# A change to a kernel

A Trainium2 kernel in raw Bass. Each change is traced through the code before it is run; then its result is given, and at the end why.

## The inputs

From the reference program:

~~~python
kernel_name = 'mk_conv_attn_hybrid_d4_conv_nhwc256_r4_d57b45'
~~~

The reference program's inputs, by name, type and shape:

~~~text
x: float32 [32, 16, 16, 64]
L0_conv_Wq: float32 [64, 64]
L0_conv_bq: float32 [64]
L0_conv_Wk: float32 [64, 64]
L0_conv_bk: float32 [64]
L0_conv_Wv: float32 [64, 64]
L0_conv_bv: float32 [64]
L0_conv_Wo: float32 [64, 64]
L0_conv_bo: float32 [64]
L0_conv_logit_scale: float32 [8, 1, 1]
L0_conv_cpb_w1: float32 [128, 2]
L0_conv_cpb_b1: float32 [128]
L0_conv_cpb_w2: float32 [8, 128]
L1_conv_Wr: float32 [64, 16]
L1_conv_br: float32 [16]
L1_conv_gamma: float32 [16]
L1_conv_beta: float32 [16]
L1_conv_mean: float32 [16]
L1_conv_var: float32 [16]
L1_conv_Ws: float32 [16, 144]
L1_conv_bs: float32 [144]
L1_conv_Wi: float32 [64, 64]
L1_conv_bi: float32 [64]
L2_attn_W_qkv: float32 [64, 192]
L2_attn_b_qkv: float32 [192]
L2_attn_W_out: float32 [64, 64]
L2_attn_b_out: float32 [64]
L2_ffn_Wr: float32 [64, 8]
L2_ffn_br: float32 [8]
L2_ffn_W1: float32 [8, 64, 128]
L2_ffn_b1: float32 [8, 128]
L2_ffn_W2: float32 [8, 128, 64]
L2_ffn_b2: float32 [8, 64]
L2_ffn_gamma: float32 [64]
L2_ffn_beta: float32 [64]
L3_attn_w_norm1: float32 [64]
L3_attn_w_qkv: float32 [64, 192]
L3_attn_w_out: float32 [64, 64]
L3_attn_b_out: float32 [64]
L3_attn_w_norm2: float32 [64]
L3_ffn_router_w: float32 [8, 64]
L3_ffn_w1: float32 [8, 682, 64]
L3_ffn_w2: float32 [8, 64, 682]
L3_ffn_w3: float32 [8, 682, 64]
~~~

## The kernel

This version passes the check below. Parts that the changes do not touch are left out, as marked.

~~~python
import concourse.bass as bass
# ... lines 2 to 8 stand in the diff
STOP_AFTER = 5
B, HH, WW, C = 32, 16, 16, 64
HALF = B // 2
N = HH * WW
P = 2 * C
COLS = HALF * N
CHUNK = 512
NCH = COLS // CHUNK
WS, SS, HEADS, DH = 8, 4, 8, 8
WT = WS * WS
NWIN = N // WT
PAIRS = COLS // WT
HP = HEADS // 2
VW = 34
RR, KK, PH = 16, 9, HH + 2
# ... lines 24 to 32 stand in the diff
        + [f"w2c{h}" for h in range(HEADS)] + [f"b1_{e}" for e in range(E)]
        + [f"b2_{e}" for e in range(E)] + [f"brr{k}" for k in range(2 * E)]
        + [f"rank{e}" for e in range(E)])
M = {n: i for i, n in enumerate(MATS)}
V = {n: i for i, n in enumerate(VECS)}
STEPS = {
# ... lines 39 to 65 left out
    "l3_vector": [("a4", 8), ("n4", 8), ("k4_neg", 8), ("v4_kept", 8), ("q4_neg", 8),
                  ("o4", 8), ("h4", 8), ("x5_part", 8), ("m4", 8), ("x5_ready", 8), ("a5", 8)],
# ... lines 68 to 70 left out
for _group, _steps in STEPS.items():
    _base = 0
    for _step, _n in _steps:
# ... lines 74 to 80 stand in the diff
        sems = {}
        def S(step):
            name = PLACE.get(step, (step, 0))[0]
            if name not in sems:
                sems[name] = nc.alloc_semaphore(name)
            return sems[name]
        def when(step, n):
            return S(step), PLACE.get(step, (step, 0))[1] + n
        X = sb("X", [P, COLS])
        A = sb("A", [P, COLS])
        T1 = sb("T1", [P, COLS])
        T2 = sb("T2", [P, COLS])
        T34 = sb("T34", [P, 2 * COLS])
        T3, T4 = T34[:, 0:COLS], T34[:, COLS:2 * COLS]
# ... lines 95 to 102 stand in the diff
        small = sb("small", [P, 1024])
        bank = [ctx.enter_context(nc.psum_tensor(f"bank{i}", [P, CHUNK], F32)) for i in range(NCH)]
        def mat(name):
            return mats[:, M[name], :]
        def vec(name, n=1):
            return vecs[:, V[name]:V[name] + n]
        def ch(t, c, p0=0, p1=P):
            return t[p0:p1, c * CHUNK:(c + 1) * CHUNK]
# ... lines 111 to 123 left out
        stage = sb("stage", [P, 4608])
# ... lines 125 to 129 left out
        PT = [stage[:, 3584 + s * 512:4096 + s * 512] for s in range(2)]
# ... lines 131 to 191 left out
        def ln_tensor(pe, t, src, ready, val, left=None):
# ... lines 193 to 252 left out
        def reused(eng, name, n, per=1):
            if not isinstance(n, int) or n >= 2:
                eng.wait_ge(*when(name, (n - 1) * per))
        def steps2(eng, f, last):
            for k in range(2):
                f(k, k)
            with eng.Fori(1, HALF // 2) as b:
                for p in range(2):
                    f(b * 2 + p, p)
            for k in range(HALF, HALF + last):
                f(k, k % 2)
# ... lines 264 to 269 stand in the diff
                nc.vector.tensor_copy(ch(X, c), ch(X, c)).then_inc(S("final"), 1)
        route = sb("route", [HALF, 512])
        lg, lc, ld, wk, o1, o2 = (route[:, 16 * i:16 * i + 16] for i in range(6))
        lg3, wk3, o13, o23 = (v.rearrange("p (h e) -> p h e", e=E) for v in (lg, wk, o1, o2))
        s2a, s2b, s2f = route[:, 96:98], route[:, 98:100], route[:, 100:102]
# ... lines 275 to 290 stand in the diff
        block = ctx.enter_context(nc.Block())
        @block.sync
        def _(sp):
            sp.dma_start(T1[:, :], xw_d).then_inc(S("loaded_xw"), 16)
            sp.dma_start(mats[:, :, :], mats_d).then_inc(S("loaded_mats"), 16)
            sp.dma_start(vecs[:, :], vecs_d).then_inc(S("loaded_vecs"), 16)
            sp.dma_start(T2[0:2, :], feats_d).then_inc(S("loaded_feats"), 16)
            sp.dma_start(cw1, cw1_d).then_inc(S("loaded_feats"), 16)
            sp.dma_start(wmask, wmask_d).then_inc(S("loaded_wmask"), 16)
            sp.dma_start(X[:, :], xi_d).then_inc(S("loaded_xi"), 16)
            sp.wait_ge(*when("l0_obd", PAIRS))
            sp.wait_ge(*when("l0_pv", PAIRS))
            sp.dma_start(taps, taps_d).then_inc(S("loaded_taps"), 16)
            sp.dma_start(wexp, wexp_d).then_inc(S("loaded_taps"), 16)
            sp.wait_ge(*when("loaded_taps", 32))
            sp.dma_start(up2[:, :, :, :], w1l2_d).then_inc(S("loaded_l2"), 16)
# ... lines 307 to 319 stand in the diff
            sp.wait_ge(*when("stored", 16 * NCH))
        @block.gpsimd
        def _(pool):
            nc.gpsimd.memset(big[:, 0:PAIRS * HP * VW], 0.0).then_inc(S("vx_zero"), 1)
            def stage_keys(k, w):
# ... lines 325 to 327 left out
                pool.wait_ge(*when("q_norm", (NCH if not isinstance(n, int) else n // NWIN // 2 + 1)))
                pool.wait_ge(*when("k_norm", (NCH if not isinstance(n, int) else n // NWIN // 2 + 1)))
# ... lines 330 to 341 left out
            nc.gpsimd.memset(big[:, 0:HALF * PH * PH], 0.0).then_inc(S("pad_zero"), 1)
# ... lines 343 to 346 left out
            def gate_w2(k, p):
# ... lines 348 to 350 left out
                if not isinstance(b, int) or b >= 2:
                    pool.wait_ge(*when("down3", E * (b - 1)))
                for h in range(2):
                    nc.gpsimd.tensor_tensor(
                        W2G[p][:, 512 * h:512 * h + 512].rearrange("p (e c) -> p e c", e=E), w2l2[:, :, :],
# ... lines 356 to 367 stand in the diff
            for j in range(2):
                nc.vector.tensor_copy(VX[:, :, 32 + j], vec(f"par{j}").broadcast_to([P, PAIRS * HP])) \
# ... lines 370 to 372 left out
            bz = ch(T3, 1)
            nc.vector.tensor_scalar(bz, ch(T3, 0), 1.0, None, ALU.add).then_inc(S("bias_v"), 1)
            dve.wait_ge(*when("bias_v", 1))
            nc.vector.reciprocal(ch(T3, 2), bz).then_inc(S("bias_v"), 1)
# ... lines 377 to 455 left out
            for wy, iy, r, nr in runs:
                for wx, ix, q, nq in runs:
                    xv = Xi[:, :, r:r + nr, q:q + nq]
# ... lines 459 to 463 left out
                    nc.vector.tensor_copy(ch(X, c), ch(X, c)).then_inc(S("final"), 1)
# ... lines 465 to 566 left out
            def link(instruction):
                links[0] += 1
                instruction.then_inc(S("link"), 1)
                dve.wait_ge(*when("link", links[0]))
# ... lines 571 to 681 left out
            for c in range(NCH):
                dve.wait_ge(*when("z4", c + 1))
                dve.wait_ge(*when("num4", c + 1))
                nc.vector.tensor_tensor(ch(T1, c), bank[4 + c % 4][:, :], ch(T3, c), ALU.mult).then_inc(S("o4"), 1)
# ... lines 686 to 689 left out
            for c in range(NCH):
                dve.wait_ge(*when("h4", c + 1))
                nc.vector.tensor_tensor(ch(X, c), ch(X, c), ch(T4, c), ALU.add).then_inc(S("x5_part"), 1)
# ... lines 693 to 696 left out
            for c in range(NCH):
                dve.wait_ge(*when("m4", c + 1))
                nc.vector.tensor_tensor(ch(X, c), ch(X, c), ch(T4, c), ALU.add).then_inc(S("x5_ready"), 1)
            if stop == 4:
                finish(dve, "x5_ready")
# ... lines 702 to 760 stand in the diff
            for c in range(2 * NCH):
                act.wait_ge(*when("bias_hid", c + 1))
                nc.scalar.activation(ch(T34, c), bank[c % NCH][:, :], ACT.Relu, bias=vec("cb1")) \
                    .then_inc(S("bias_relu"), 1)
            act.wait_ge(*when("bias_z", 1))
            nc.scalar.activation(ch(T3, 0), bank[0][:, :], ACT.Exp, scale=-1.0).then_inc(S("bias_exp"), 1)
            act.wait_ge(*when("lsc", 1))
            nc.scalar.activation(qscale, lsc, ACT.Exp).then_inc(S("qscale"), 1)
            gn_scalar(act, "g0")
            for t, T in (("q", T1), ("k", T2)):
                for c in range(NCH):
# ... lines 772 to 774 left out
                    nc.scalar.activation(ch(T3, c), ch(T, c), ACT.Square).then_inc(S(t + "_sq"), 1)
                for c in range(NCH):
                    act.wait_ge(*when(t + "_clip", c + 1))
                    nc.scalar.activation(ch(T3, c), ch(T3, c), ACT.Sqrt).then_inc(S(t + "_len"), 1)
# ... lines 779 to 873 left out
            for t, T in (("k", T3), ("q", T2)):
                for c in range(NCH):
                    act.wait_ge(*when(t + "4_neg", c + 1))
                    nc.scalar.activation(ch(T, c), ch(T, c), ACT.Exp).then_inc(S(t + "4_exp"), 1)
            for c in range(NCH):
                act.wait_ge(*when("den4", c + 1))
                nc.scalar.activation(ch(T3, c), bank[c % 4][:, :], ACT.Ln, bias=vec("eps6")).then_inc(S("z4_ln"), 1)
                act.wait_ge(*when("z4_ln", c + 1))
                nc.scalar.activation(ch(T3, c), ch(T3, c), ACT.Exp, scale=-1.0).then_inc(S("z4"), 1)
            rms_scalar(act, "m4", T4, "h4", "eps6")
            if stop == 4:
# ... lines 885 to 908 stand in the diff
            pe.wait_ge(*when("loaded_vecs", 16))
            pe.wait_ge(*when("loaded_feats", 32))
            for c in range(2 * NCH):
                if c >= NCH:
                    pe.wait_ge(*when("bias_relu", c - NCH + 1))
                keys = T2[0:2, c * 4 * WT:(c + 1) * 4 * WT].rearrange("p (k q) -> p k q", k=4)
# ... lines 915 to 917 left out
            for key in range(WT):
                mm = nc.tensor.matmul(bank[0][:, key * HEADS:(key + 1) * HEADS],
                                      T34[:, key * 128:(key + 1) * 128],
                                      vec("w2c0", HEADS), start=True, stop=True)
            mm.then_inc(S("bias_z"), 1)
# ... lines 923 to 938 left out
            for g in range(PAIRS // 4):
# ... lines 940 to 943 left out
                for i in range(4):
                    n = 4 * g + i
                    for x in range(2):
                        mm = nc.tensor.matmul(
# ... lines 948 to 951 left out
            def attention(k, w):
# ... lines 953 to 958 left out
                if n is not None:
                    pe.wait_ge(*when("l0_exp", n + 1))
                    reused(pe, "l0_pt", n)
                    for g in range(HP):
                        mm = nc.tensor.transpose(bank[2 + s][:, g * 128:(g + 1) * 128],
# ... lines 964 to 966 left out
                if n is not None:
                    pe.wait_ge(*when("l0_pt", n + 1))
                    reused(pe, "l0_obd", n)
                    for g in range(HP):
                        mm = nc.tensor.matmul(bank[4 + s][:, g * VW:(g + 1) * VW], PT[s][:, g * 128:(g + 1) * 128],
# ... lines 972 to 1028 left out
            for c in range(NCH):
                for j in range(4):
                    mm = nc.tensor.matmul(bank[c][:, j * 128:(j + 1) * 128],
# ... lines 1032 to 1034 left out
            for c in range(NCH):
                pe.wait_ge(*when("k2_biased", c + 1))
                for j in range(4):
                    mm = nc.tensor.matmul(bank[c][:, j * 128:(j + 1) * 128],
# ... lines 1039 to 1057 left out
                nc.tensor.matmul(bank[c % 4][:, :], mat("sum"), ch(T2, c), start=True, stop=True) \
# ... lines 1059 to 1062 left out
                nc.tensor.matmul(bank[4 + c % 4][:, :], mat("sum"), ch(T4, c), start=True, stop=True) \
# ... lines 1064 to 1075 left out
            for c in range(NCH):
                pe.wait_ge(*when("q2_ready", c + 1))
                for i in range(2):
# ... lines 1079 to 1081 left out
                    mm = nc.tensor.matmul(bank[c][:, i * N:(i + 1) * N], KVS[:, b, :], T2[:, b * N:(b + 1) * N],
# ... lines 1083 to 1093 left out
            nc.tensor.matmul(bank[0][0:HALF, 0:16], xmean, mat("rt3")[:, 0:16], start=True, stop=True) \
                .then_inc(S("r3_logits"), 1)
            pe.wait_ge(*when("r3_rw", 1))
            nc.tensor.matmul(bank[1][0:HALF, 0:16], vec("one")[0:HALF, :].broadcast_to([HALF, HALF]), lc,
                             start=True, stop=True).then_inc(S("r3_load"), 1)
            pe.wait_ge(*when("r3_diag", 1))
            nc.tensor.matmul(bank[2][:, 0:256], vec("one")[0:HALF, :].broadcast_to([HALF, 128]), gdiag,
                             start=True, stop=True).then_inc(S("r3_gates"), 1)
            pe.wait_ge(*when("gates2", 1))
            pe.wait_ge(*when("loaded_l2", 32))
            def down3(u, e, p):
                pe.wait_ge(*when("hid3", u + 1))
                for h in range(2):
                    mm = nc.tensor.matmul(bank[4 + p][64 * h:64 * h + 64, 0:N],
                                          W2G[p][:, 512 * h + C * e:512 * h + C * e + C],
                                          HID[e % 4][:, N * h:N * h + N], start=(e == 0), stop=(e == E - 1),
                                          skip_group_check=True)
                mm.then_inc(S("down3"), 1)
            def experts(k, p):
                b, done = at2(k, 0), at2(k, 1)
                for e in range(E):
                    if b is not None:
# ... lines 1116 to 1118 left out
                        for h in range(2):
                            mm = nc.tensor.matmul(bank[e % 4][:, N * h:N * h + N], up2[:, h, e, :],
# ... lines 1121 to 1138 left out
            for c in range(NCH):
                pe.wait_ge(*when("n4", c + 1))
                for j in range(4):
                    mm = nc.tensor.matmul(bank[c][:, j * 128:(j + 1) * 128],
# ... lines 1143 to 1145 left out
            for c in range(NCH):
                pe.wait_ge(*when("k4_elu", c + 1))
                for j in range(4):
                    mm = nc.tensor.matmul(bank[c][:, j * 128:(j + 1) * 128],
# ... lines 1150 to 1153 left out
            for b in range(HALF):
                for j in range(2):
                    tile = slice((2 * b + j) * 128, (2 * b + j + 1) * 128)
                    mm = nc.tensor.matmul(bank[b // 4][:, (b % 4) * 128:(b % 4 + 1) * 128], T3[:, tile], T4[:, tile],
                                          start=(j == 0), stop=(j == 1))
                mm.then_inc(S("kv4"), 1)
            for b in range(HALF):
                for j in range(2):
                    mm = nc.tensor.matmul(bank[4][:, b:b + 1], T3[:, (2 * b + j) * 128:(2 * b + j + 1) * 128],
# ... lines 1163 to 1167 left out
                nc.tensor.matmul(bank[c][:, :], mat("wq4"), ch(T1, c), start=True, stop=True) \
# ... lines 1169 to 1171 left out
            for c in range(NCH):
                if c >= 4:
                    pe.wait_ge(*when("z4", c - 3))
                    pe.wait_ge(*when("o4", c - 3))
                for t, W, k in (("den4", KSS, 0), ("num4", KVS, 4)):
                    for i in range(2):
                        b = 2 * c + i
                        mm = nc.tensor.matmul(bank[k + c % 4][:, i * N:(i + 1) * N], W[:, b, :],
                                              T2[:, b * N:(b + 1) * N], start=True, stop=True)
                    mm.then_inc(S(t), 1)
            pe.wait_ge(*when("o4", NCH))
            for c in range(NCH):
                nc.tensor.matmul(bank[c][:, :], mat("wo4"), ch(T1, c), start=True, stop=True) \
# ... lines 1185 to 1188 left out
            ln_tensor(pe, "a5", X, "x5_ready", lambda c: c + 1)
            pe.wait_ge(*when("a5", NCH))
            for j in range(TILES):
# ... lines 1192 to 1237 stand in the diff
    m[:a, :b] = w
    m[64:64 + a, b:2 * b] = w
    return m
def constants():
    eye = np.eye(128, dtype=np.float32)
    same = np.kron(np.eye(2), np.ones((64, 64))).astype(np.float32)
    pair = np.kron(np.eye(64), np.ones((2, 2))).astype(np.float32) / 2
    head = np.kron(np.eye(16), np.ones((8, 8))).astype(np.float32)
    stack = np.zeros((128, 128), np.float32)
    stack[:, 0:64] = np.concatenate([np.eye(64)] * 2, 0)
    par = (np.arange(32) // 8) % 2
# ... lines 1249 to 1255 stand in the diff
    tbl = tbl / (ws - 1) * 8.0
    tbl = np.sign(tbl) * np.log2(np.abs(tbl) + 1.0) / np.log2(8.0)
    tbl = tbl.reshape(-1, 2).astype(np.float32)
    c = np.stack(np.meshgrid(np.arange(ws), np.arange(ws), indexing="ij")).reshape(2, -1)
# ... lines 1260 to 1281 left out
def kernel(x, **w):
# ... lines 1283 to 1286 left out
    mats, feats, wmask, taps, widx = constants()
# ... lines 1288 to 1333 left out
    for h in range(2):
        for t in range(KK):
# ... lines 1336 to 1338 left out
    up2 = np.zeros((128, 2, E, FH), np.float32)
    for h in range(2):
# ... lines 1341 to 1347 stand in the diff
            up[64 * h:64 * h + 64, :, :w[key].shape[1]] = w[key].transpose(2, 0, 1)
        arr[name] = up
    down = np.zeros((E, hid, C), np.float32)
    down[:, :w["L3_ffn_w2"].shape[2]] = w["L3_ffn_w2"].transpose(0, 2, 1)
    arr["w2l3"] = np.ascontiguousarray(down.reshape(E, NHB, HB, C).transpose(2, 0, 1, 3))
    nc = _bacc.Bacc("TRN2", target_bir_lowering=False, num_devices=1)
    args, arrays = [], {}
    for name in _INS:
        a = arr[name]
# ... lines 1357 to 1363 stand in the diff
~~~

## The check

Each version is built for the chip and then run in the instruction-level simulator with its race detector on. The run must end, and the outputs must be finite and agree with the reference within bounds. A version can fail by a data race, a semaphore race, a deadlock, NaN or inf, wrong values, a read of memory that it has not written, or a refusal by the build. The simulator fills memory that was never written with NaN and refuses most reads of bytes that still belong to an earlier tile. The race detector takes semaphore waits and drains, with what follows from them, as order. Queue order serves between TensorE's matmuls and transposes, except in the row-tile case below; on another engine it does not order a compute instruction's write after an earlier compute instruction's read, whatever the distance. It also counts as data races, when nothing orders them, two engines on one PSUM bank and 32-partition quadrant, reads included; two matmuls from different row tiles of one tiling mode into one bank and quadrant; and two Pool instructions in which different Q7 cores both read or both write the same 16 partitions, the cores being counted from each operand's start partition. A wait on an engine's compute instruction covers its earlier compute instructions. Most reads of SBUF or PSUM bytes last written under another tensor's name are refused, padding included.

## Change 1, to the kernel above

~~~diff
--- before.py
+++ after.py
@@ -2,7 +2,8 @@
 from concourse import mybir
 from contextlib import ExitStack
 import numpy as np
-F32 = mybir.dt.float32
+F32, F16 = mybir.dt.float32, mybir.dt.float16
+I32, U32 = mybir.dt.int32, mybir.dt.uint32
 ALU = mybir.AluOpType
 ACT = mybir.ActivationFunctionType
 AX = mybir.AxisListType.X
@@ -24,9 +25,12 @@
 E, FH = 8, 128
 HB, NHB = 114, 6
 TILES = COLS // 128
+HID3 = HB * NHB
+SLOTS = 256
+NT = (2 * COLS + E * (SLOTS - 1)) // SLOTS
 MATS = ["ident", "mean", "centre", "pair", "head", "sum", "stack",
         "wq0", "wk0", "wv0", "wo0", "wi1", "wr1", "wq2t", "wk2t", "wv2", "wo2",
-        "wq4", "wk4", "wv4", "wo4", "rt3", "rt5"]
+        "wq4", "wk4", "wv4", "wo4", "rt3", "rt5", "before", "iota"]
 VECS = (["bq0", "bk0", "bv0", "bo0", "ls0", "bi1", "br1", "ga1", "be1", "mu1", "va1",
          "bq2", "bk2", "bv2", "bo2", "ga3", "be3", "n14", "bo4", "n24", "cb1",
          "eps6", "eps5", "eps3", "tiny", "ln20", "ln16", "guard", "one", "par0", "par1", "half0", "half1"]
@@ -74,7 +78,7 @@
         PLACE[_step] = _group, _base
         _base += _n
 def network(nc, xw_d, xi_d, mats_d, vecs_d, feats_d, cw1_d, wmask_d, taps_d, wexp_d,
-            w1l2_d, w2l2_d, w1l3_d, w3l3_d, w2l3_d, out_d, stop):
+            w1l2_d, w2l2_d, w1l3_d, w3l3_d, w2l3_d, out_d, slots_d, results_d, stop):
     with ExitStack() as ctx:
         def sb(name, shape):
             return ctx.enter_context(nc.sbuf_tensor(name, shape, F32))
@@ -95,8 +99,12 @@
         big = sb("big", [P, 11264])
         KVS = sb("KVS", [P, HALF, 128])
         KSS = sb("KSS", [P, HALF, 128])
-        up2 = sb("up2", [P, 2, E, FH])
-        w2l2 = sb("w2l2", [FH, E, C])
+        l2w = sb("l2w", [P, 2 * E * FH + 2 * E * C])
+        up2 = l2w[:, 0:2 * E * FH].rearrange("p (h e n) -> p h e n", h=2, e=E)
+        w2l2 = l2w[:, 2 * E * FH:2 * E * FH + E * C].rearrange("p (e c) -> p e c", e=E)
+        index = ctx.enter_context(nc.sbuf_tensor("index", [P, 2, 2 * TILES], U32))
+        ident16 = ctx.enter_context(nc.sbuf_tensor("ident16", [P, 128], F16))
+        expert = ctx.enter_context(nc.sbuf_tensor("expert", [1, 2, NT], I32))
         rows = sb("rows", [P, 2, 128])
         mats = sb("mats", [P, len(MATS), 128])
         vecs = sb("vecs", [P, len(VECS)])
@@ -264,6 +272,14 @@
         def at2(k, lag):
             n = k - lag
             return n if not isinstance(k, int) or 0 <= n < HALF else None
+        def steps3(eng, f):
+            for r in range(3):
+                f(0, r)
+            with eng.Fori(1, 2 * NT // 3) as b:
+                for r in range(3):
+                    f(b, r)
+        def later(n, k):
+            return not isinstance(n, int) or n >= k
         def finish(dve, ready):
             dve.wait_ge(*when(ready, NCH))
             for c in range(NCH):
@@ -275,16 +291,30 @@
         gdiag = route[:, 256:512]
         lg5, wk5, o15, o25 = (ch(T1, i).rearrange("p (n e) -> p n e", e=E) for i in range(4))
         s5a, s5b, s5f = (T1[:, 2048 + 64 * i:2112 + 64 * i] for i in range(3))
-        gates5 = ch(T1, 0)
-        up1w = big[:, 0:E * HB * NHB].rearrange("p (e n) -> p e n", e=E)
-        up3w = big[:, E * HB * NHB:2 * E * HB * NHB].rearrange("p (e n) -> p e n", e=E)
-        downw = T3[0:HB, 0:E * NHB * C].rearrange("p (e k n) -> p e k n", e=E, k=NHB)
-        XM = [T4[:, CHUNK * i:CHUNK * i + CHUNK] for i in range(2)]
-        GC = T4[:, 3072:3136]
-        G5 = [T4[:, 1024 + CHUNK * i:1536 + CHUNK * i] for i in range(2)]
-        Y5 = [T4[:, 2048 + CHUNK * i:2560 + CHUNK * i] for i in range(2)]
-        S5 = [stage[0:HB, 512 * i:512 * i + 512] for i in range(2)]
-        H5 = [stage[0:HB, 1024 + 512 * i:1536 + 512 * i] for i in range(2)]
+        sel5, tot5, pre5a, pre5b, pos5, prod5 = (ch(T3, i) for i in range(6))
+        nt5, end5, end5b, start5 = (T3[:, 3072 + 16 * i:3088 + 16 * i] for i in range(4))
+        slot5 = T3[:, 3200:3328]
+        cmp5 = T3[0:1, 3328:3328 + 2 * NT * E]
+        exp5 = T3[0:1, 4000:4000 + 2 * NT]
+        big16 = big[:, :].bitcast(F16)
+        ups = big16[:, 0:E * 4 * HID3].rearrange("p (e v n) -> p e v n", e=E, v=4)
+        downs = l2w[:, :].bitcast(F16)[0:HB, 0:E * NHB * 2 * C].rearrange("p (n) -> p n")
+        w2v = downs.rearrange("p (e k v c) -> p e k v c", e=E, k=NHB, v=2)
+        WS5 = [stage[:, HID3 * i:HID3 * i + HID3] for i in range(2)]
+        zeros5 = stage[:, 2560:4608]
+        rows5 = T2[:, :].bitcast(F16)
+        rows5v = rows5.rearrange("p (j h v) -> p j h v", h=2, v=128)
+        xtok = T4.rearrange("p (j h c) -> p j h c", h=2, c=C)
+        G5 = [t.rearrange("p (j k c) -> p j k c", k=2, c=C) for t in (A[:, :], X[:, :])]
+        s16 = stage[:, :].bitcast(F16)
+        XS = [s16[:, 256 * i:256 * i + 256].rearrange("p (i v) -> p i v", v=128) for i in range(3)]
+        XT = [s16[:, 768 + 256 * i:1024 + 256 * i] for i in range(3)]
+        HI5 = [s16[0:HB, 1536 + 256 * i:1792 + 256 * i] for i in range(3)]
+        LO5 = [s16[0:HB, 2304 + 256 * i:2560 + 256 * i] for i in range(3)]
+        S5 = [stage[0:HB, 1536 + 256 * i:1792 + 256 * i] for i in range(3)]
+        H5 = [stage[0:HB, 2304 + 256 * i:2560 + 256 * i] for i in range(3)]
+        Y5 = [stage[:, 3072 + 128 * i:3200 + 128 * i].rearrange("p (i c) -> p i c", c=C) for i in range(3)]
+        M5 = stage[:, 3456:3968].rearrange("p (j k c) -> p j k c", k=2, c=C)
         HID = [stage[:, 512 * i:512 * i + 512] for i in range(4)]
         W2G = [stage[:, 2048 + 1024 * i:3072 + 1024 * i] for i in range(2)]
         CAPACITY = float(-(-B * N * 5 // 4 // E))
@@ -307,13 +337,59 @@
             sp.dma_start(w2l2[:, :, :], w2l2_d).then_inc(S("loaded_l2"), 16)
             sp.wait_ge(*when("loaded_l2", 32))
             if stop == 5:
-                sp.wait_ge(*when("tap_summed", NCH * KK))
-                sp.dma_start(up1w, w1l3_d).then_inc(S("loaded_l3"), 16)
-                sp.dma_start(up3w, w3l3_d).then_inc(S("loaded_l3"), 16)
-                sp.wait_ge(*when("z4", NCH))
-                sp.wait_ge(*when("o4", NCH))
-                sp.dma_start(downw, w2l3_d).then_inc(S("loaded_l3"), 16)
-                sp.wait_ge(*when("loaded_l3", 48))
+                sp.wait_ge(*when("zeros5", 1))
+                for h in range(2):
+                    flat = slots_d[h].rearrange("(p a) v -> p (a v)", p=128)
+                    n = NT * SLOTS
+                    for i in range(3):
+                        sp.dma_start(flat[:, i * n // 3:(i + 1) * n // 3],
+                                     zeros5.bitcast(F16)[:, 0:n // 3]).then_inc(S("slots_zero"), 16)
+                sp.wait_ge(*when("slots_zero", 96))
+                for i in range(2 * E):
+                    if i >= 2:
+                        sp.wait_ge(*when("ups_split", 2 * (i - 1)))
+                    sp.dma_start(WS5[i % 2], (w1l3_d, w3l3_d)[i % 2][:, i // 2, :]).then_inc(S(f"loaded_l3_{i % 2}"), 16)
+                for e in range(E):
+                    i = 2 * E + e
+                    sp.wait_ge(*when("ups_split", 2 * (i - 1)))
+                    sp.dma_start(WS5[i % 2][0:HB, 0:NHB * C], w2l3_d[:, e, :, :].rearrange("p k c -> p (k c)")) \
+                        .then_inc(S(f"loaded_l3_{i % 2}"), 16)
+                def load5(t, s, h):
+                    if later(t, 3):
+                        sp.wait_ge(*when("turned5", t - 2))
+                    for i in range(2):
+                        sp.dma_start(XS[s][:, i, :], slots_d[h][bass.ds((t - h * NT) * SLOTS + 128 * i, 128), :]) \
+                            .then_inc(S(f"loaded_xs_{s}"), 16)
+                def store5(t, s, h):
+                    sp.wait_ge(*when("y5", t + 1))
+                    for i in range(2):
+                        sp.dma_start(results_d[h][bass.ds((t - h * NT) * SLOTS + 128 * i, 128), :], Y5[s][:, i, :]) \
+                            .then_inc(S(f"stored_y_{s}"), 16)
+                sp.wait_ge(*when("scattered_0", 16 * 2 * TILES))
+                for t in range(3):
+                    load5(t, t, 0)
+                with sp.Fori(0, NT // 3 - 1) as b:
+                    for r in range(3):
+                        store5(b * 3 + r, r, 0)
+                        load5(b * 3 + (r + 3), r, 0)
+                sp.wait_ge(*when("scattered_1", 16 * 2 * TILES))
+                for r in range(3):
+                    store5(NT - 3 + r, r, 0)
+                    load5(NT + r, r, 1)
+                with sp.Fori(NT // 3, 2 * NT // 3 - 1) as b:
+                    for r in range(3):
+                        store5(b * 3 + r, r, 1)
+                        load5(b * 3 + (r + 3), r, 1)
+                for r in range(3):
+                    store5(2 * NT - 3 + r, r, 1)
+                out5 = out_d.rearrange("p (j h c) -> p j h c", h=2, c=C)
+                for h in range(2):
+                    for c in range(NCH):
+                        sp.wait_ge(*when("mixed5", h * NCH + c + 1))
+                        sp.dma_start(out5[:, 4 * c:4 * c + 4, h, :], xtok[:, 4 * c:4 * c + 4, h, :]) \
+                            .then_inc(S("stored"), 16)
+                sp.wait_ge(*when("stored", 16 * 2 * NCH))
+                return
             for c in range(NCH):
                 sp.wait_ge(*when("final", c + 1))
                 sp.dma_start(ch(out_d, c), ch(X, c)).then_inc(S("stored"), 16)
@@ -356,12 +432,46 @@
                         gates2[:, bass.ds(b * 16 + 8 * h, E)].unsqueeze(2).broadcast_to([P, E, C]), ALU.mult) \
                         .then_inc(S("w2_gated"), 1)
             steps2(pool, gate_w2, 0)
+            if stop < 5:
+                return
+            pool.wait_ge(*when("down3", E * HALF))
+            nc.gpsimd.memset(zeros5, 0.0).then_inc(S("zeros5"), 1)
+            for i in range(3 * E):
+                pool.wait_ge(*when(f"loaded_l3_{i % 2}", 16 * (i // 2 + 1)))
+                if i < 2 * E:
+                    src, hi, lo = WS5[i % 2], ups[:, i // 2, 2 * (i % 2), :], ups[:, i // 2, 2 * (i % 2) + 1, :]
+                else:
+                    src = WS5[i % 2][0:HB, 0:NHB * C].rearrange("p (k c) -> p k c", c=C)
+                    hi, lo = w2v[:, i - 2 * E, :, 0, :], w2v[:, i - 2 * E, :, 1, :]
+                nc.gpsimd.tensor_copy(hi, src).then_inc(S("ups_split"), 1)
+                pool.wait_ge(*when("ups_split", 2 * i + 1))
+                nc.gpsimd.tensor_tensor(lo, src, hi, ALU.subtract).then_inc(S("ups_split"), 1)
+            pool.wait_ge(*when("index5", 2))
+            pool.wait_ge(*when("rows5_low", NCH))
+            pool.wait_ge(*when("slots_zero", 96))
+            for h in range(2):
+                for j in range(TILES):
+                    for k in range(2):
+                        n = 2 * j + h
+                        pool.indirect_dma_start(
+                            slots_d[h], bass.IndirectOffsetOnAxis(ap=index[:, k, n:n + 1], axis=0),
+                            rows5[:, n * 128:(n + 1) * 128], None).then_inc(S(f"scattered_{h}"), 16)
+            for h in range(2):
+                for s in range(3):
+                    pool.wait_ge(*when(f"stored_y_{s}", 32 * NT // 3 * (h + 1)))
+                for j in range(TILES):
+                    for k in range(2):
+                        n = 2 * j + h
+                        pool.indirect_dma_start(
+                            G5[h][:, j, k, :], None, results_d[h],
+                            bass.IndirectOffsetOnAxis(ap=index[:, k, n:n + 1], axis=0)).then_inc(S(f"gathered_{h}_{j // 4}"), 16)
         @block.vector
         def _(dve):
             dve.wait_ge(*when("loaded_mats", 16))
             dve.wait_ge(*when("loaded_vecs", 16))
             nc.vector.tensor_tensor(hmask, mats[:, M["head"], 0:64:8], mats[:, M["head"], 64:128:8],
                                     ALU.add).then_inc(S("hmask"), 1)
+            nc.vector.tensor_copy(ident16[:, :], mat("ident")).then_inc(S("ident16"), 1)
             nc.vector.tensor_scalar(lsc, vec("ls0"), float(np.log(np.float32(100.0))), None, ALU.min) \
                 .then_inc(S("lsc"), 1)
             dve.wait_ge(*when("vx_zero", 1))
@@ -702,59 +812,104 @@
                 return
             ln_vector(dve, "a5", A)
             dve.wait_ge(*when("r5_logits", 1))
-            link(nc.vector.tensor_copy(gates5, bank[0][:, :]))
+            link(nc.vector.tensor_copy(ch(T1, 0), bank[0][:, :]))
             softmax_vector(P, 2 * TILES, lg5, s5a, "sm4")
             top2(P, 2 * TILES, lg5, wk5, o15, o25, s5a, s5b, s5f)
             link(nc.vector.tensor_tensor(s5f, s5a, s5b, ALU.add))
             link(nc.vector.tensor_scalar(s5f, s5f, 1e-9, None, ALU.add))
             link(nc.vector.reciprocal(s5f, s5f))
-            link(nc.vector.tensor_tensor(o15, o15, o25, ALU.add))
-            link(nc.vector.tensor_tensor(lg5, lg5, o15, ALU.mult))
-            nc.vector.tensor_tensor(lg5, lg5, s5f.unsqueeze(2).broadcast_to([P, 2 * TILES, E]), ALU.mult) \
-                .then_inc(S("gates5"), 1)
-            def weigh5(u, e, h, c):
-                s, q = e % 2, slice(64 * h, 64 * h + 64)
-                dve.wait_ge(*when("down5", (u + 1) * NHB))
-                dve.wait_ge(*when("g5_kept", u + 1))
-                nc.vector.tensor_tensor(Y5[s][q, :], bank[6 + s][q, :], G5[s][q, :], ALU.mult) \
-                    .then_inc(S("y5"), 1)
-                dve.wait_ge(*when("y5", u + 1))
-                if not isinstance(u, int) or u:
-                    dve.wait_ge(*when("y5_added", u))
-                xv = X[q, bass.ds(c * CHUNK, CHUNK)]
-                nc.vector.tensor_tensor(xv, xv, Y5[s][q, :], ALU.add).then_inc(S("y5_added"), 1)
-            def chunk5_vector(c):
-                for h in range(2):
-                    if not isinstance(c, int) or c:
-                        dve.wait_ge(*when("up5", (2 * c + h - 1) * E * NHB))
-                    nc.vector.tensor_tensor(XM[h], A[:, bass.ds(c * CHUNK, CHUNK)],
-                                            vec(f"half{h}").broadcast_to([P, CHUNK]), ALU.mult) \
-                        .then_inc(S("x5_masked"), 1)
-                if not isinstance(c, int) or c:
-                    dve.wait_ge(*when("g5_rows", 2 * c * E))
-                nc.vector.tensor_copy(GC, gates5[:, bass.ds(c * 64, 64)]).then_inc(S("g5_chunk"), 1)
-                for h in range(2):
-                    for e in range(E):
-                        u = (2 * c + h) * E + e
-                        for k in range(NHB):
-                            n, s = u * NHB + k, k % 2
-                            dve.wait_ge(*when("silu5", n + 1))
-                            if not isinstance(n, int) or n >= 2:
-                                dve.wait_ge(*when("down5", n - 1))
-                            nc.vector.tensor_tensor(H5[s], bank[2 + s][0:HB, :], S5[s], ALU.mult) \
-                                .then_inc(S("hid5"), 1)
-                        if e:
-                            weigh5(u - 1, e - 1, h, c)
-                        elif h:
-                            weigh5(u - 1, E - 1, 0, c)
-                weigh5((2 * c + 1) * E + E - 1, E - 1, 1, c)
-            dve.wait_ge(*when("gates5", 1))
-            chunk5_vector(0)
-            with dve.Fori(1, NCH) as c:
-                chunk5_vector(c)
-            dve.wait_ge(*when("y5_added", NCH * 2 * E))
-            for c in range(NCH):
-                nc.vector.tensor_copy(ch(X, c), ch(X, c)).then_inc(S("final"), 1)
+            link(nc.vector.tensor_tensor(s5a, s5a, s5f, ALU.mult))
+            link(nc.vector.tensor_tensor(s5b, s5b, s5f, ALU.mult))
+            nc.vector.tensor_tensor(sel5, ch(T1, 2), ch(T1, 3), ALU.add).then_inc(S("sel5"), 1)
+            dve.wait_ge(*when("counted5", 2))
+            link(nc.vector.tensor_copy(tot5, bank[2][:, :]))
+            src, dst = tot5, pre5a
+            for d in (1, 2, 4, 8, 16):
+                w = 16 * d
+                nc.vector.tensor_copy(dst[:, 0:w], src[:, 0:w]).then_inc(S("pre5"), 1)
+                link(nc.vector.tensor_tensor(dst[:, w:], src[:, w:], src[:, 0:CHUNK - w], ALU.add))
+                src, dst = dst, (pre5b if dst is pre5a else pre5a)
+                dve.wait_ge(*when("pre5", {1: 1, 2: 2, 4: 3, 8: 4, 16: 5}[d]))
+            incl = src
+            link(nc.vector.tensor_scalar(nt5, incl[:, CHUNK - 16:], 1.0 / SLOTS,
+                                         (SLOTS - 1) / SLOTS - 0.5 + 0.5 / SLOTS, ALU.mult, ALU.add))
+            link(nc.vector.tensor_scalar(nt5, nt5, 2.0 ** 23, None, ALU.add))
+            link(nc.vector.tensor_scalar(nt5, nt5, -2.0 ** 23, None, ALU.add))
+            src, dst = nt5, end5
+            for d in (1, 2, 4):
+                s3_, d3_ = (v.rearrange("p (h e) -> p h e", e=E) for v in (src, dst))
+                link(nc.vector.tensor_copy(d3_[:, :, 0:d], s3_[:, :, 0:d]))
+                link(nc.vector.tensor_tensor(d3_[:, :, d:], s3_[:, :, d:], s3_[:, :, 0:E - d], ALU.add))
+                src, dst = dst, (end5b if dst is end5 else end5)
+            ends = src
+            link(nc.vector.tensor_tensor(start5, ends, nt5, ALU.subtract))
+            link(nc.vector.tensor_tensor(incl, incl, tot5, ALU.subtract))
+            link(nc.vector.tensor_tensor(pos5, incl, bank[1][:, :], ALU.add))
+            pos5v = pos5.rearrange("p (j g) -> p j g", g=16)
+            link(nc.vector.scalar_tensor_tensor(pos5v, start5.unsqueeze(1).broadcast_to([P, TILES, 16]),
+                                                float(SLOTS), pos5v, ALU.mult, ALU.add))
+            for k, one in enumerate((ch(T1, 2), ch(T1, 3))):
+                link(nc.vector.tensor_tensor(prod5, one, pos5, ALU.mult))
+                link(nc.vector.tensor_reduce(slot5[:, 64 * k:64 * k + 64],
+                                             prod5.rearrange("p (n e) -> p n e", e=E), AX, ALU.add))
+                nc.vector.tensor_copy(index[:, k, :], slot5[:, 64 * k:64 * k + 64]).then_inc(S("index5"), 1)
+            c5 = cmp5.rearrange("p (h t e) -> p h t e", h=2, e=E)
+            for h in range(2):
+                link(nc.vector.tensor_tensor(
+                    c5[:, h], mats[0:1, M["iota"], 0:NT].unsqueeze(2).broadcast_to([1, NT, E]),
+                    ends[0:1, E * h:E * h + E].unsqueeze(1).broadcast_to([1, NT, E]), ALU.is_ge))
+            link(nc.vector.tensor_reduce(exp5, cmp5.rearrange("p (t e) -> p t e", e=E), AX, ALU.add))
+            link(nc.vector.tensor_scalar(exp5, exp5, float(E - 1), None, ALU.min))
+            nc.vector.tensor_copy(expert[:, :, :].rearrange("p h t -> p (h t)"), exp5).then_inc(S("expert5"), 1)
+            for c in range(NCH):
+                dve.wait_ge(*when("rows5_high", c + 1))
+                r = rows5v[:, 4 * c:4 * c + 4]
+                nc.vector.tensor_tensor(r[:, :, :, C:], bank[3 + c % 4][:, :].rearrange("p (j h c) -> p j h c", h=2, c=C),
+                                        r[:, :, :, 0:C], ALU.subtract).then_inc(S("rows5_low"), 1)
+            def tile_vector(b, s):
+                t = 3 * b + s
+                for k in range(NHB):
+                    n, q = t * NHB + k, k % 3
+                    dve.wait_ge(*when("silu5", n + 1))
+                    if later(n, 3):
+                        dve.wait_ge(*when("low5", n - 2))
+                    nc.vector.tensor_tensor(H5[q], bank[q][0:HB, SLOTS:], S5[q], ALU.mult).then_inc(S("hid5"), 1)
+                    if later(n, 1):
+                        low5(n - 1, (k - 1) % 3)
+                    if k == 4 and later(t, 1):
+                        sum5(t - 1, (s - 1) % 3, b - 1 if s == 0 else b)
+            def low5(n, q):
+                dve.wait_ge(*when("high5", n + 1))
+                if later(n, 3):
+                    dve.wait_ge(*when("down5", n - 2))
+                nc.vector.tensor_tensor(LO5[q], H5[q], HI5[q], ALU.subtract).then_inc(S("low5"), 1)
+            def sum5(t, s, b):
+                dve.wait_ge(*when("down5", NHB * t + NHB))
+                if later(t, 3):
+                    dve.wait_ge(*when(f"stored_y_{s}", 32 * b))
+                y = bank[3 + s][:, 0:256].rearrange("p (i v c) -> p i v c", v=2, c=C)
+                nc.vector.tensor_copy(Y5[s], y[:, :, 0, :]).then_inc(S("y5_high"), 1)
+                dve.wait_ge(*when("y5_high", t + 1))
+                nc.vector.tensor_tensor(Y5[s], Y5[s], y[:, :, 1, :], ALU.add).then_inc(S("y5"), 1)
+            steps3(dve, tile_vector)
+            last = 2 * NT * NHB - 1
+            low5(last, (NHB - 1) % 3)
+            sum5(2 * NT - 1, 2, 2 * NT // 3 - 1)
+            dve.wait_ge(*when("xtok", NCH))
+            for h in range(2):
+                for c in range(NCH):
+                    n = h * NCH + c
+                    dve.wait_ge(*when(f"gathered_{h}_{c}", 16 * 8))
+                    g = G5[h][:, 4 * c:4 * c + 4]
+                    for k, gate in enumerate((s5a, s5b)):
+                        gk = gate.rearrange("p (j h) -> p j h", h=2)[:, 4 * c:4 * c + 4, h]
+                        nc.vector.tensor_tensor(M5[:, :, k, :], g[:, :, k, :], gk.unsqueeze(2).broadcast_to([P, 4, C]),
+                                                ALU.mult).then_inc(S("mix5"), 1)
+                    dve.wait_ge(*when("mix5", 2 * n + 2))
+                    link(nc.vector.tensor_tensor(M5[:, :, 0, :], M5[:, :, 0, :], M5[:, :, 1, :], ALU.add))
+                    xv = xtok[:, 4 * c:4 * c + 4, h, :]
+                    nc.vector.tensor_tensor(xv, xv, M5[:, :, 0, :], ALU.add).then_inc(S("mixed5"), 1)
+                    dve.wait_ge(*when("mixed5", n + 1))
         @block.scalar
         def _(act):
             act.wait_ge(*when("loaded_vecs", 16))
@@ -885,24 +1040,43 @@
                 return
             ln_scalar(act, "a5", "eps5")
             act.wait_ge(*when("sm4_in", 1))
-            nc.scalar.activation(gates5, gates5, ACT.Exp).then_inc(S("sm4_exp"), 1)
-            def chunk5_scalar(c):
-                for h in range(2):
-                    for e in range(E):
-                        u = (2 * c + h) * E + e
-                        act.wait_ge(*when("g5_rows", u + 1))
-                        if not isinstance(u, int) or u >= 2:
-                            act.wait_ge(*when("y5", u - 1))
-                        nc.scalar.activation(G5[e % 2], bank[4 + e % 2][:, :], ACT.Copy).then_inc(S("g5_kept"), 1)
-                        for k in range(NHB):
-                            n, s = u * NHB + k, k % 2
-                            act.wait_ge(*when("up5", n + 1))
-                            if not isinstance(n, int) or n >= 2:
-                                act.wait_ge(*when("hid5", n - 1))
-                            nc.scalar.activation(S5[s], bank[s][0:HB, :], ACT.Silu).then_inc(S("silu5"), 1)
-            chunk5_scalar(0)
-            with act.Fori(1, NCH) as c:
-                chunk5_scalar(c)
+            nc.scalar.activation(ch(T1, 0), ch(T1, 0), ACT.Exp).then_inc(S("sm4_exp"), 1)
+            for c in range(NCH):
+                act.wait_ge(*when("x_turned", c + 1))
+                nc.scalar.activation(ch(T4, c), bank[3 + c % 4][:, :], ACT.Copy).then_inc(S("xtok"), 1)
+            for c in range(NCH):
+                act.wait_ge(*when("a_turned", c + 1))
+                nc.scalar.activation(rows5v[:, 4 * c:4 * c + 4, :, 0:C],
+                                     bank[3 + c % 4][:, :].rearrange("p (j h c) -> p j h c", h=2, c=C), ACT.Copy) \
+                    .then_inc(S("rows5_high"), 1)
+            def turned_x(t, s):
+                act.wait_ge(*when("turned5", t + 1))
+                nc.scalar.activation(XT[s], bank[6][:, 0:SLOTS], ACT.Copy).then_inc(S("xt5"), 1)
+            def high5(n, q):
+                act.wait_ge(*when("hid5", n + 1))
+                if later(n, 3):
+                    act.wait_ge(*when("down5", n - 2))
+                nc.scalar.activation(HI5[q], H5[q], ACT.Copy).then_inc(S("high5"), 1)
+            def tile_scalar(t, s, final=False):
+                for k in range(NHB):
+                    n, q = t * NHB + k, k % 3
+                    act.wait_ge(*when("up5", n + 1))
+                    if later(n, 3):
+                        act.wait_ge(*when("hid5", n - 2))
+                    nc.scalar.activation(S5[q], bank[q][0:HB, 0:SLOTS], ACT.Silu).then_inc(S("silu5"), 1)
+                    if later(n, 1):
+                        high5(n - 1, (k - 1) % 3)
+                    if k == 3 and not final:
+                        turned_x(t + 1, (s + 1) % 3)
+            turned_x(0, 0)
+            for t in range(3):
+                tile_scalar(t, t)
+            with act.Fori(1, 2 * NT // 3 - 1) as b:
+                for r in range(3):
+                    tile_scalar(b * 3 + r, r)
+            for t in range(2 * NT - 3, 2 * NT):
+                tile_scalar(t, t % 3, final=(t == 2 * NT - 1))
+            high5(2 * NT * NHB - 1, (NHB - 1) % 3)
         @block.tensor
         def _(pe):
             pe.wait_ge(*when("loaded_mats", 16))
@@ -1192,46 +1366,82 @@
                 mm = nc.tensor.matmul(bank[0][:, 16 * j:16 * j + 16], A[:, j * 128:(j + 1) * 128],
                                       mat("rt5")[:, 0:16], start=True, stop=True)
             mm.then_inc(S("r5_logits"), 1)
-            pe.wait_ge(*when("gates5", 1))
-            pe.wait_ge(*when("loaded_l3", 48))
-            def down5(n, h, e, k):
-                pe.wait_ge(*when("hid5", n + 1))
-                nc.tensor.matmul(bank[6 + e % 2][64 * h:64 * h + 64, :], downw[:, e, k, :], H5[k % 2],
-                                 start=(k == 0), stop=(k == NHB - 1)).then_inc(S("down5"), 1)
-            def chunk5_tensor(c):
-                pe.wait_ge(*when("g5_chunk", c + 1))
-                for h in range(2):
-                    pe.wait_ge(*when("x5_masked", 2 * c + h + 1))
-                    for e in range(E):
-                        u = (2 * c + h) * E + e
-                        if not isinstance(u, int) or u >= 2:
-                            pe.wait_ge(*when("g5_kept", u - 1))
-                        for j in range(4):
-                            mm = nc.tensor.matmul(
-                                bank[4 + e % 2][:, j * 128:(j + 1) * 128],
-                                GC[:, j * 16 + h * E + e:j * 16 + h * E + e + 1].broadcast_to([P, 128]),
-                                mat("ident"), start=True, stop=True)
-                        mm.then_inc(S("g5_rows"), 1)
-                        for k in range(NHB):
-                            n = u * NHB + k
-                            if not isinstance(n, int) or n >= 2:
-                                pe.wait_ge(*when("hid5", n - 1))
-                            nc.tensor.matmul(bank[k % 2][0:HB, :], up1w[:, e, k * HB:(k + 1) * HB], XM[h],
-                                             start=True, stop=True)
-                            nc.tensor.matmul(bank[2 + k % 2][0:HB, :], up3w[:, e, k * HB:(k + 1) * HB], XM[h],
-                                             start=True, stop=True).then_inc(S("up5"), 1)
-                            if k == 1 and (not isinstance(u, int) or u >= 2):
-                                pe.wait_ge(*when("y5", u - 1))
-                            if k:
-                                down5(n - 1, h, e, k - 1)
-                            elif e:
-                                down5(n - 1, h, e - 1, NHB - 1)
-                            elif h:
-                                down5(n - 1, 0, E - 1, NHB - 1)
-                down5(n, 1, E - 1, NHB - 1)
-            chunk5_tensor(0)
-            with pe.Fori(1, NCH) as c:
-                chunk5_tensor(c)
+            for t, T, free in (("x_turned", X, "xtok"), ("a_turned", A, "rows5_low")):
+                for c in range(NCH):
+                    if t == "a_turned" and c < 4:
+                        pe.wait_ge(*when("xtok", c + 5))
+                    elif c >= 4:
+                        pe.wait_ge(*when(free, c - 3))
+                    for j in range(4):
+                        mm = nc.tensor.transpose(bank[3 + c % 4][:, j * 128:(j + 1) * 128],
+                                                 T[:, (4 * c + j) * 128:(4 * c + j + 1) * 128], mat("ident"))
+                    mm.then_inc(S(t), 1)
+                if t == "x_turned":
+                    pe.wait_ge(*when("sel5", 1))
+                    for i, w in ((1, mat("before")), (2, vec("one").broadcast_to([P, 128]))):
+                        nc.tensor.matmul(bank[i][:, :], w, sel5, start=True, stop=True).then_inc(S("counted5"), 1)
+            pe.wait_ge(*when("ident16", 1))
+            pe.wait_ge(*when("expert5", 1))
+            pe.wait_ge(*when("rows5_low", NCH))
+            pe.wait_ge(*when("index5", 2))
+            pe.wait_ge(*when("ups_split", 2 * 3 * E))
+            def turn5(b, s):
+                t = 3 * b + s
+                pe.wait_ge(*when(f"loaded_xs_{s}", 32 * (b + 1)))
+                if later(t, 1):
+                    pe.wait_ge(*when("xt5", t))
+                for i in range(2):
+                    mm = nc.tensor.matmul(bank[6][:, i * 128:(i + 1) * 128], XS[s][:, i, :], ident16[:, :],
+                                          start=True, stop=True)
+                mm.then_inc(S("turned5"), 1)
+            def down5(n, t, k, s, e):
+                pe.wait_ge(*when("low5", n + 1))
+                if k == 0 and later(t, 3):
+                    pe.wait_ge(*when("y5", t - 2))
+                q = k % 3
+                w = e * (NHB * 2 * C) + k * 2 * C
+                for v, H in enumerate((LO5[q], HI5[q])):
+                    for i in range(2):
+                        mm = nc.tensor.matmul(bank[3 + s][:, i * 128:(i + 1) * 128], H[:, i * 128:(i + 1) * 128],
+                                              downs[:, bass.ds(w, 2 * C)], start=(k == 0 and v == 0 and i == 0),
+                                              stop=(k == NHB - 1 and v == 1 and i == 1), skip_group_check=True)
+                mm.then_inc(S("down5"), 1)
+            table = expert[:, :, :].rearrange("p h t -> p (h t)")
+            def expert_of(t):
+                return nc.tensor.value_load(table[0:1, bass.ds(t, 1)], min_val=0, max_val=E - 1)
+            def tile_tensor(b, s, final=False, before=None):
+                t = 3 * b + s
+                e = expert_of(t)
+                pe.wait_ge(*when("xt5", t + 1))
+                for k in range(NHB):
+                    n, q = t * NHB + k, k % 3
+                    if later(n, 3):
+                        pe.wait_ge(*when("hid5", n - 2))
+                    for v in range(4):
+                        mm = nc.tensor.matmul(bank[q][0:HB, SLOTS * (v // 2):SLOTS * (v // 2) + SLOTS],
+                                              big16[:, bass.ds(e * (4 * HID3) + (v * HID3 + k * HB), HB)], XT[s],
+                                              start=(v % 2 == 0), stop=(v % 2 == 1))
+                    mm.then_inc(S("up5"), 1)
+                    if k >= 3:
+                        down5(n - 3, t, k - 3, s, e)
+                    elif before is not None:
+                        down5(n - 3, t - 1, k + 3, (s - 1) % 3, before)
+                    if k == 2 and not final:
+                        turn5(b + 1 if s == 2 else b, (s + 1) % 3)
+                return e
+            turn5(0, 0)
+            e = tile_tensor(0, 0)
+            for t in range(1, 3):
+                e = tile_tensor(0, t, before=e)
+            with pe.Fori(1, 2 * NT // 3 - 1) as b:
+                e = expert_of(b * 3 - 1)
+                for r in range(3):
+                    e = tile_tensor(b, r, before=e)
+            e = expert_of(2 * NT - 4)
+            for t in range(2 * NT - 3, 2 * NT):
+                e = tile_tensor(t // 3, t % 3, final=(t == 2 * NT - 1), before=e)
+            for k in range(3, NHB):
+                down5((2 * NT - 1) * NHB + k, 2 * NT - 1, k, 2, e)
 def blocks(w):
     a, b = w.shape
     m = np.zeros((128, 128), np.float32)
@@ -1249,7 +1459,8 @@
     stack[:64, 64:96] = par == 0
     stack[64:, 64:96] = par == 1
     mats = {"ident": eye, "mean": same / 64, "centre": eye - same / 64, "pair": pair, "head": head,
-            "sum": same, "stack": stack}
+            "sum": same, "stack": stack, "before": np.triu(np.ones((128, 128), np.float32), 1),
+            "iota": np.tile(np.arange(128, dtype=np.float32), (128, 1))}
     ws = WS
     r = np.arange(-(ws - 1), ws, dtype=np.float32)
     tbl = np.stack(np.meshgrid(r, r, indexing="ij"), axis=-1)
@@ -1341,7 +1552,7 @@
         up2[64 * h:64 * h + 64, h] = w["L2_ffn_W1"].transpose(1, 0, 2)
     arr["w1l2"] = up2
     arr["w2l2"] = np.ascontiguousarray(w["L2_ffn_W2"].transpose(1, 0, 2))
-    hid = HB * NHB
+    hid = HID3
     for name, key in (("w1l3", "L3_ffn_w1"), ("w3l3", "L3_ffn_w3")):
         up = np.zeros((128, E, hid), np.float32)
         for h in range(2):
@@ -1357,7 +1568,12 @@
         arrays[f"in_{name}"] = a
         args.append(nc.dram_tensor(f"in_{name}", a.shape, F32, kind="ExternalInput").ap())
     args.append(nc.dram_tensor("out_0", (P, COLS), F32, kind="ExternalOutput").ap())
+    n = NT * SLOTS
+    args.append([nc.dram_tensor(f"slots{h}", (n, 2 * C), F16, kind="Internal").ap() for h in range(2)])
+    args.append([nc.dram_tensor(f"results{h}", (n, C), F32, kind="Internal").ap() for h in range(2)])
     network(nc, *args, STOP_AFTER)
     r = _run(nc, [arrays], core_ids=[0])
     y = np.asarray(r.results[0]["out_0"])
-    return y.reshape(2, C, HALF, HH, WW).transpose(0, 2, 3, 4, 1).reshape(B, HH, WW, C)
+    if STOP_AFTER < 5:
+        return y.reshape(2, C, HALF, HH, WW).transpose(0, 2, 3, 4, 1).reshape(B, HH, WW, C)
+    return y.reshape(128, TILES, 2, C).transpose(2, 1, 0, 3).reshape(B, HH, WW, C)
~~~

### Trace

1. Hunks in order.
 - Types and constants: HID3=684, SLOTS=256, NT=(8192+2040)//256=39; mats "before" and "iota".
 - Buffers: `l2w` holds up2 and w2l2; `index`, `ident16` and `expert` are new.
 - Views over T1, T3, big, l2w, stage, T2, T4, A and X, and the helper `steps3`.
 - SP: zeroes `slots`, streams weights through WS5, loads XS, stores Y5, writes the output.
 - Pool: zeros5, fp16 hi/lo split, scatter, gather.
 - DVE: routing indices, rows5_low, H5, LO5, Y5, mixing.
 - ACT: xtok, rows5_high, XT, S5, HI5.
 - PE: transposes on banks 3-6, counts on banks 1-2, up on 0-2, down on 3-5, turn on 6.
 - Host: matrices, two pairs of internal DRAM tensors, new output order.

2. Do the views fit? big16 has 22528 halves and `ups` takes 8·4·684=21888. `l2w` has 3072 words, 6144 halves, and `downs` takes 8·6·128=6144. rows5 is 64·128=8192 halves of T2. One third of a slots row is 78·128/3=3328 halves and zeros5 holds 4096. Each fits.

3. SBUF total in bytes: X, A, T1, T2 and T34 98304; big 45056; KVS and KSS 16384; l2w 12288; mats 12800; vecs 324; small 4096; stage 18432; route 2048; rows 1024; index, ident16 and expert 512+256+312. That is 211836. The Trainium skill's SBUF page gives about 208 KiB usable, so about 1,000 remain. Lines 111-123 and 125-129 are left out and could allocate more. This is a residual risk and no finding. The number of semaphores also rises by roughly 39 (16 of them `gathered_*`) against a base that is not fully shown.

4. Does overwriting `l2w`, big and stage meet live readers? Pool waits `down3, E * HALF` before zeros5. That covers PE's up2, HID and W2G reads, and pool's w2l2 reads were ended by w2_gated ahead of those matmuls. SP starts WS5 only after `zeros5`.

5. WS5 recycling: load i waits `2 * (i - 1)`, the split count after i-2. Pool waits 16·(i//2+1) on one of two semaphores, so one load per semaphore is in flight. XS sits at words 0-384, inside WS5[0]. The last reader is i=22; pool's `2 * i + 1` wait at i=23 (47) covers it before the scatters are issued. The last split, i=23, reads 684-1068, which XT and HI5 reuse; PE waits `ups_split, 2 * 3 * E` before turn5, and ACT follows turned5. That gap is closed too.

6. Routing. `before` is strictly upper triangular, so lhsT.T @ sel counts earlier partitions. The five doubling steps span 32 blocks of 16, and `dst is pre5a` alternates the targets. For the ceiling, 256m gives m+0.498, rounding to m; 256m+1 gives m+0.502, rounding to m+1. End sums over d=1,2,4 finish in end5 with nt5 intact. At most 39 tiles per half follow. `is_ge` against ends, summed and clamped to 7, gives the expert. Indices are below 9984 and exact in fp32. The body of `top2` is left out, so one-hot rows are taken from its former use.

7. Transposes and banks. x_turned c≥4 waits xtok c-3; a_turned c<4 waits xtok c+5, the tile four later in the same bank; c≥4 waits rows5_low. ACT's read precedes DVE's through rows5_high. Could this deadlock? DVE reaches rows5_low after counted5, which PE issues before a_turned. No cycle. Up on banks 0-2 starts after expert5, past DVE's reads of banks 0, 1 and 2.

8. Up pipeline. Tile 0, k=0: v=0 starts and clears bank 0, v=1 accumulates into 0:256, v=2 clears bits and writes 256:512, v=3 accumulates. The PSUM page says clearing removes bits and not data, so the first half survives. At n=3 PE waits hid5 1, releasing bank 0 from ACT and DVE. H5[q] waits low5 n-2, which itself follows high5. S5 waits hid5 n-2; HI5 and LO5 wait down5 n-2. All are depth three with matching counts.

9. Down pipeline. PE at step n issues n-3, needing low5 n-2; DVE emits that at its step n-2, whose up5 has been issued. Only the first of the matmuls in a bank uses start; the i=1 columns find clear bits and overwrite. DVE sum5(t-1) at k=4 needs down5 6t, issued by PE at step 6t+2. Bank 3+s waits y5 t-2 before restart. The last tile 77 ends with k=3..5, and low5(467), high5(467) and sum5(77) are present.

10. Tile traffic. SP loads 0-2, the first loop stores 0-35 and loads 3-38, then stores 36-38 and loads 39-41, the second loop stores 39-74 and loads 42-77, then 75-77 are stored. Load t waits turned5 t-2. Is the XS prefix safe with shared semaphores? The next load into slot s follows the previous turn, so 32·(b+1) is unambiguous. Y5 reuse waits stored_y 32·b, and the next store follows y5. Store 0 needs tile 1, already loaded, so no cycle appears.

11. PE loop edges: Fori(1,25) covers tiles 3-74, with `expert_of(b * 3 - 1)` reloading the previous expert; 75-77 follow `expert_of(2 * NT - 4)`=74. ACT splits likewise; DVE runs b=1..25. XT reuse: ACT's write for t+1 follows up5 of tile t, past the readers of t-2.

12. DRAM. Zeroing is waited at 96; each half scatters 64 DMAs, 1024, before its loads. Rows are unique by construction, and halves use separate tensors. Could the detector treat two scatters on one tensor as overlapping? The skill's DMA page warns only of repeated indices within one DMA and of unordered dependent DMAs; unique rows satisfy that, if actual rows are compared. All 9984 result rows are stored before gathering, at 13·32=416 then 832.

13. New operands. sum5 has one PSUM input; Pool touches no PSUM; narrow outputs go to SBUF. All Pool operands start at partition 0. PE matmuls have fp16 on both sides.

14. Mixing: gather group c has 4·2 DMAs, 128. M5 is rewritten after `mixed5, n + 1`. A and X are overwritten after stored_y, long after PE's transposes. Output layout p (j h c) matches the host reshape.

15. Weighing: no printed line fails. The riskiest new access is XS landing on WS5[0], closed by the ups_split wait at 47 and scattered_0. Residual doubts are space, semaphore count and the treatment of indirect scatters. A pass is forecast.

Verdict before the run: it passes the check (chance of passing: 71 in 100).

### Result

The version passed the check.

## Why change 1 passed

A near version failed with a semaphore race:

~~~text
SemaphoreRace: Pool (I-570) waits for semaphore $112 loaded_l3 >= 16, which can be met by SP (I-75) (incremented it to 16) and also by SP (I-76) (incremented it to 32): on hardware the wait may pass after either.
~~~

From that version to this one (the hunks that bear on the fault; 13 others are left out):

~~~diff
--- before.py
+++ after.py
@@ -349,11 +349,10 @@
                     if i >= 2:
                         sp.wait_ge(*when("ups_split", 2 * (i - 1)))
-                    sp.dma_start(WS5[i % 2], (w1l3_d, w3l3_d)[i % 2][:, i // 2, :]).then_inc(S("loaded_l3"), 16)
+                    sp.dma_start(WS5[i % 2], (w1l3_d, w3l3_d)[i % 2][:, i // 2, :]).then_inc(S(f"loaded_l3_{i % 2}"), 16)
                 for e in range(E):
                     i = 2 * E + e
                     sp.wait_ge(*when("ups_split", 2 * (i - 1)))
                     sp.dma_start(WS5[i % 2][0:HB, 0:NHB * C], w2l3_d[:, e, :, :].rearrange("p k c -> p (k c)")) \
-                        .then_inc(S("loaded_l3"), 16)
-                sp.wait_ge(*when("loaded_l3", 16 * 3 * E))
+                        .then_inc(S(f"loaded_l3_{i % 2}"), 16)
                 def load5(t, s, h):
                     if later(t, 3):
@@ -440,5 +438,5 @@
             nc.gpsimd.memset(zeros5, 0.0).then_inc(S("zeros5"), 1)
             for i in range(3 * E):
-                pool.wait_ge(*when("loaded_l3", 16 * (i + 1)))
+                pool.wait_ge(*when(f"loaded_l3_{i % 2}", 16 * (i // 2 + 1)))
                 if i < 2 * E:
                     src, hi, lo = WS5[i % 2], ups[:, i // 2, 2 * (i % 2), :], ups[:, i // 2, 2 * (i % 2) + 1, :]
~~~

The likeliest place to break was the streamed weight loads. Loads 0 and 1 leave SP with nothing between them, because the wait `ups_split, 2 * (i - 1)` starts at i = 2. In the near version both incremented `loaded_l3`, and Pool waited for 16. The message says I-570's `>= 16` can be met by I-75 or I-76; they raise the semaphore to 16 and to 32, so they are its first two increments, loads 0 and 1. Pool could then split WS5[0] before its load landed.

Here the increment is `S(f"loaded_l3_{i % 2}")`, and Pool waits `16 * (i // 2 + 1)` on the slot's own semaphore. Load i on that semaphore is issued only after the splits of load i-2, which followed Pool's wait for that load, so one load per semaphore is in flight. The rule comes from the message and from the Trainium skill's DMA page: two DMAs in flight must not share a semaphore if a wait is to identify one of them.

The same cure stands in `loaded_xs_{s}`, `stored_y_{s}` and `gathered_{h}_{j // 4}`. In `down5` only v = 0, i = 0 starts at k = 0. By the PSUM page a start on the second column half too would clear the first's bits, and the first partial sum would be overwritten.

On a chip. No chip run of this version is shown, and a pass in the simulator leaves that open.

The trace in hindsight. The forecast was right. Step 5 decided it: "one load per semaphore is in flight". Step 10 made the same argument for XS, and step 9 closed the shared bank's start flag.

Step 13 is false in "PE matmuls have fp16 on both sides": the two `counted5` matmuls and the `x_turned`/`a_turned` transposes use F32 operands on both sides. Only the `turn5`, up and `down5` matmuls use fp16.

The pass settles step 3's doubts about space (211836 bytes, about 1,000 left, lines 111-129 partly left out) and semaphore count, and step 12's doubt about indirect scatters, as far as the build and simulator go. Step 6 rested on the unseen body of `top2`.

To carry over. When a double-buffered DMA stream replaces one-time loads, check for each wait below the final count whether a DMA on that semaphore that the wait does not count can already be in flight before those it counts have landed. One semaphore per slot, with each reload held until the slot's reader has passed its wait, closes it.
